# Layer-0 start-up: first chunk's layer norm rebuilt across the Scalar, Vector, GpSimd and Tensor engines

A Trainium2 kernel in raw Bass, reviewed for correctness before it was run.

## The reference

~~~python
import numpy as np
import jax
import jax.numpy as jnp
def _softmax(x, axis=-1):
    return jax.nn.softmax(x, axis=axis)
def _gelu(x):
    return jax.nn.gelu(x, approximate=True)
def _silu(x):
    return jax.nn.silu(x)
def _sigmoid(x):
    return jax.nn.sigmoid(x)
def _layernorm(x, axis=-1, eps=1e-05):
    m = jnp.mean(x, axis=axis, keepdims=True)
    v = jnp.var(x, axis=axis, keepdims=True)
    return (x - m) / jnp.sqrt(v + eps)
def _scatter_add(tgt, idx, src, axis=0):
    return tgt.at[idx].add(src)
def _segment_sum(src, seg, n):
    return jax.ops.segment_sum(src, seg, n)
kernel_name = 'mk_recurrent_d2_jaxref_r8_622134'
def setup_inputs(seed: int=0):
    np.random.seed(seed)
    _w = jnp.asarray
    def _L0_attn_setup():
        import jax, jax.numpy as jnp
        import numpy as np
        import math
        D_MODEL = 256
        D_STATE = 32
        R_MIN = 0.0
        R_MAX = 0.9
        MAX_PHASE = 6.283185307179586
        B_SZ = 4
        T_LEN = 256
        key = jax.random.key(seed)
        k_x, k_bre, k_bim, k_cre, k_cim = jax.random.split(key, 5)
        x = jax.random.normal(k_x, (B_SZ, T_LEN, D_MODEL), dtype=jnp.float32)
        u = np.linspace(0.0, 1.0, D_STATE, dtype=np.float64)
        mag_init = np.clip(R_MIN + (R_MAX - R_MIN) * u, 1e-06, 1.0 - 1e-06)
        nu_init = -np.log(mag_init)
        nu_log = jnp.asarray(np.log(np.clip(np.expm1(nu_init), 1e-06, None)), dtype=jnp.float32)
        theta_log = jnp.asarray(np.linspace(math.log(0.0001), math.log(MAX_PHASE), D_STATE), dtype=jnp.float32)
        B_re = jax.random.normal(k_bre, (D_STATE, D_MODEL), dtype=jnp.float32) / math.sqrt(D_MODEL)
        B_im = jax.random.normal(k_bim, (D_STATE, D_MODEL), dtype=jnp.float32) / math.sqrt(D_MODEL)
        C_re = jax.random.normal(k_cre, (D_MODEL, D_STATE), dtype=jnp.float32) / math.sqrt(D_STATE)
        C_im = jax.random.normal(k_cim, (D_MODEL, D_STATE), dtype=jnp.float32) / math.sqrt(D_STATE)
        D = jnp.ones((D_MODEL,), dtype=jnp.float32)
        return {'x': x, 'nu_log': nu_log, 'theta_log': theta_log, 'B_re': B_re, 'B_im': B_im, 'C_re': C_re, 'C_im': C_im, 'D': D}
    _L0_attn_in = _L0_attn_setup()
    def _L0_ffn_setup():
        import jax, jax.numpy as jnp
        import numpy as np
        L, N, E, H, K = (256, 8, 256, 1024, 8)
        key = jax.random.key(seed)
        ks = jax.random.split(key, 6)
        return {'x': jax.random.normal(ks[0], (L, N, E), dtype=jnp.float32), 'proj1': jax.random.normal(ks[1], (H, E), dtype=jnp.float32) * 0.02, 'proj1_bias': jax.random.normal(ks[2], (H,), dtype=jnp.float32) * 0.02, 'proj2': jax.random.normal(ks[3], (E, H), dtype=jnp.float32) * 0.02, 'proj2_bias': jax.random.normal(ks[4], (E,), dtype=jnp.float32) * 0.02, 'gate_w': jax.random.normal(ks[5], (E, K), dtype=jnp.float32)}
    _L0_ffn_in = _L0_ffn_setup()
    def _L1_attn_setup():
        import jax, jax.numpy as jnp
        import numpy as np
        D_MODEL = 256
        N_HEADS = 16
        QK_ROPE = 64
        QK_NOPE = 128
        KV_LORA = 64
        V_DIM = 128
        QK_DIM = QK_ROPE + QK_NOPE
        RMS_EPS = 1.1920928955078125e-07
        def apply_rope(x, base=10000.0):
            B, S, H, D = x.shape
            freqs = 1.0 / base ** (jnp.arange(0, D, 2, dtype=jnp.float32) / D)
            t = jnp.arange(S, dtype=jnp.float32)[:, None] * freqs[None, :]
            cos = jnp.cos(t)[None, :, None, :]
            sin = jnp.sin(t)[None, :, None, :]
            x1 = x[..., 0::2]
            x2 = x[..., 1::2]
            out = jnp.stack([x1 * cos - x2 * sin, x2 * cos + x1 * sin], axis=-1)
            return out.reshape(B, S, H, D).astype(x.dtype)
        key = jax.random.key(seed)
        ks = jax.random.split(key, 6)
        s = lambda fan_in: 1.0 / np.sqrt(fan_in)
        x = jax.random.normal(ks[0], (2, 256, D_MODEL), dtype=jnp.float32)
        Wq = jax.random.normal(ks[1], (D_MODEL, N_HEADS * QK_DIM), dtype=jnp.float32) * s(D_MODEL)
        Wkv_a = jax.random.normal(ks[2], (D_MODEL, KV_LORA + QK_ROPE), dtype=jnp.float32) * s(D_MODEL)
        kv_norm_w = jnp.ones((KV_LORA,), dtype=jnp.float32)
        Wkv_b = jax.random.normal(ks[3], (KV_LORA, N_HEADS * (QK_NOPE + V_DIM)), dtype=jnp.float32) * s(KV_LORA)
        Wo = jax.random.normal(ks[4], (N_HEADS * V_DIM, D_MODEL), dtype=jnp.float32) * s(N_HEADS * V_DIM)
        return {'x': x, 'Wq': Wq, 'Wkv_a': Wkv_a, 'kv_norm_w': kv_norm_w, 'Wkv_b': Wkv_b, 'Wo': Wo}
    _L1_attn_in = _L1_attn_setup()
    def _L1_ffn_setup():
        import jax, jax.numpy as jnp
        import numpy as np
        B, S, D_IN, D_OUT, E, R = (4, 256, 256, 256, 8, 16)
        SCALING = 32.0 / 16.0
        key = jax.random.key(seed)
        ks = jax.random.split(key, 7)
        return {'x': jax.random.normal(ks[0], (B, S, D_IN), jnp.float32), 'base_w': jax.random.normal(ks[1], (D_OUT, D_IN), jnp.float32) * 0.02, 'base_b': jax.random.normal(ks[2], (D_OUT,), jnp.float32) * 0.02, 'router_w': jax.random.normal(ks[3], (E, D_IN), jnp.float32) * 0.02, 'router_b': jax.random.normal(ks[4], (E,), jnp.float32) * 0.02, 'lora_A': jax.random.normal(ks[5], (E, D_IN, R), jnp.float32) * 0.02, 'lora_B': jax.random.normal(ks[6], (E, R, D_OUT), jnp.float32) * 0.02}
    _L1_ffn_in = _L1_ffn_setup()
    _d = {'L0_attn_x': _L0_attn_in['x'], 'L0_attn_nu_log': _L0_attn_in['nu_log'], 'L0_attn_theta_log': _L0_attn_in['theta_log'], 'L0_attn_B_re': _L0_attn_in['B_re'], 'L0_attn_B_im': _L0_attn_in['B_im'], 'L0_attn_C_re': _L0_attn_in['C_re'], 'L0_attn_C_im': _L0_attn_in['C_im'], 'L0_attn_D': _L0_attn_in['D'], 'L0_ffn_proj1': _L0_ffn_in['proj1'], 'L0_ffn_proj1_bias': _L0_ffn_in['proj1_bias'], 'L0_ffn_proj2': _L0_ffn_in['proj2'], 'L0_ffn_proj2_bias': _L0_ffn_in['proj2_bias'], 'L0_ffn_gate_w': _L0_ffn_in['gate_w'], 'L1_attn_Wq': _L1_attn_in['Wq'], 'L1_attn_Wkv_a': _L1_attn_in['Wkv_a'], 'L1_attn_kv_norm_w': _L1_attn_in['kv_norm_w'], 'L1_attn_Wkv_b': _L1_attn_in['Wkv_b'], 'L1_attn_Wo': _L1_attn_in['Wo'], 'L1_ffn_base_w': _L1_ffn_in['base_w'], 'L1_ffn_base_b': _L1_ffn_in['base_b'], 'L1_ffn_router_w': _L1_ffn_in['router_w'], 'L1_ffn_router_b': _L1_ffn_in['router_b'], 'L1_ffn_lora_A': _L1_ffn_in['lora_A'], 'L1_ffn_lora_B': _L1_ffn_in['lora_B']}
    _x0 = _d['L0_attn_x']
    _d['L0_attn_x'] = jax.random.normal(jax.random.fold_in(jax.random.key(seed), 1), (16, 256, 256), dtype=_x0.dtype)
    del _x0
    return _d
def reference(L0_attn_x, L0_attn_nu_log, L0_attn_theta_log, L0_attn_B_re, L0_attn_B_im, L0_attn_C_re, L0_attn_C_im, L0_attn_D, L0_ffn_proj1, L0_ffn_proj1_bias, L0_ffn_proj2, L0_ffn_proj2_bias, L0_ffn_gate_w, L1_attn_Wq, L1_attn_Wkv_a, L1_attn_kv_norm_w, L1_attn_Wkv_b, L1_attn_Wo, L1_ffn_base_w, L1_ffn_base_b, L1_ffn_router_w, L1_ffn_router_b, L1_ffn_lora_A, L1_ffn_lora_B):
    def _L0_attn_ref(x, nu_log, theta_log, B_re, B_im, C_re, C_im, D):
        import jax, jax.numpy as jnp
        import numpy as np
        import math
        D_MODEL = 256
        D_STATE = 32
        R_MIN = 0.0
        R_MAX = 0.9
        MAX_PHASE = 6.283185307179586
        B_SZ = 4
        T_LEN = 256
        nu = jax.nn.softplus(nu_log)
        mag = jnp.exp(-jnp.exp(nu))
        theta = jnp.exp(theta_log)
        A_re = mag * jnp.cos(theta)
        A_im = mag * jnp.sin(theta)
        gamma = jnp.sqrt(jnp.clip(1.0 - mag * mag, 0.0))
        gB_re = gamma[:, None] * B_re
        gB_im = gamma[:, None] * B_im
        Bu_re = jnp.einsum('btd,nd->btn', x, gB_re)
        Bu_im = jnp.einsum('btd,nd->btn', x, gB_im)
        def step(h, bu):
            h_re, h_im = h
            bu_re, bu_im = bu
            new_re = A_re * h_re - A_im * h_im + bu_re
            new_im = A_re * h_im + A_im * h_re + bu_im
            return ((new_re, new_im), (new_re, new_im))
        Bsz = x.shape[0]
        h0 = jnp.zeros((Bsz, A_re.shape[0]), dtype=x.dtype)
        _, (H_re, H_im) = jax.lax.scan(step, (h0, h0), (jnp.swapaxes(Bu_re, 0, 1), jnp.swapaxes(Bu_im, 0, 1)))
        H_re = jnp.swapaxes(H_re, 0, 1)
        H_im = jnp.swapaxes(H_im, 0, 1)
        y = jnp.einsum('btn,dn->btd', H_re, C_re) - jnp.einsum('btn,dn->btd', H_im, C_im) + D * x
        return y
    def _L0_ffn_ref(x, proj1, proj1_bias, proj2, proj2_bias, gate_w):
        import jax, jax.numpy as jnp
        import numpy as np
        L, N, E, H, K = (256, 8, 256, 1024, 8)
        dst = jnp.argmax(jnp.einsum('lne,ek->lnk', x, gate_w), axis=-1)
        h = jax.nn.gelu(jnp.einsum('lne,he->lnh', x, proj1) + proj1_bias, approximate=False)
        out = jnp.einsum('lnh,eh->lne', h, proj2) + proj2_bias
        del dst
        return out
    def _L1_attn_ref(x, Wq, Wkv_a, kv_norm_w, Wkv_b, Wo):
        import jax, jax.numpy as jnp
        import numpy as np
        D_MODEL = 256
        N_HEADS = 16
        QK_ROPE = 64
        QK_NOPE = 128
        KV_LORA = 64
        V_DIM = 128
        QK_DIM = QK_ROPE + QK_NOPE
        RMS_EPS = 1.1920928955078125e-07
        def apply_rope(x, base=10000.0):
            B, S, H, D = x.shape
            freqs = 1.0 / base ** (jnp.arange(0, D, 2, dtype=jnp.float32) / D)
            t = jnp.arange(S, dtype=jnp.float32)[:, None] * freqs[None, :]
            cos = jnp.cos(t)[None, :, None, :]
            sin = jnp.sin(t)[None, :, None, :]
            x1 = x[..., 0::2]
            x2 = x[..., 1::2]
            out = jnp.stack([x1 * cos - x2 * sin, x2 * cos + x1 * sin], axis=-1)
            return out.reshape(B, S, H, D).astype(x.dtype)
        B, S, _ = x.shape
        q = (x @ Wq).reshape(B, S, N_HEADS, QK_DIM)
        q_nope, q_rope = (q[..., :QK_NOPE], q[..., QK_NOPE:])
        q = jnp.concatenate([q_nope, apply_rope(q_rope)], axis=-1)
        kv = x @ Wkv_a
        c_kv, k_rope = (kv[..., :KV_LORA], kv[..., KV_LORA:])
        k_rope = apply_rope(k_rope.reshape(B, S, 1, QK_ROPE))
        c_kv = c_kv * jax.lax.rsqrt(jnp.mean(c_kv * c_kv, axis=-1, keepdims=True) + RMS_EPS) * kv_norm_w
        kv = (c_kv @ Wkv_b).reshape(B, S, N_HEADS, QK_NOPE + V_DIM)
        k_nope, v = (kv[..., :QK_NOPE], kv[..., QK_NOPE:])
        k = jnp.concatenate([k_nope, jnp.broadcast_to(k_rope, (B, S, N_HEADS, QK_ROPE))], axis=-1)
        scale = 1.0 / np.sqrt(QK_DIM)
        scores = jnp.einsum('bqhd,bkhd->bhqk', q, k) * scale
        mask = jnp.tril(jnp.ones((S, S), dtype=bool))
        scores = jnp.where(mask, scores, jnp.finfo(scores.dtype).min)
        attn = jax.nn.softmax(scores, axis=-1)
        out = jnp.einsum('bhqk,bkhd->bqhd', attn, v).reshape(B, S, N_HEADS * V_DIM)
        return out @ Wo
    def _L1_ffn_ref(x, base_w, base_b, router_w, router_b, lora_A, lora_B):
        import jax, jax.numpy as jnp
        import numpy as np
        B, S, D_IN, D_OUT, E, R = (4, 256, 256, 256, 8, 16)
        SCALING = 32.0 / 16.0
        b, s, d_in = x.shape
        n = b * s
        e = lora_A.shape[0]
        d_out = lora_B.shape[-1]
        result = jnp.einsum('bsd,od->bso', x, base_w) + base_b
        logits = jnp.einsum('bsd,ed->bse', x, router_w) + router_b
        probs = jax.nn.softmax(logits.astype(jnp.float32), axis=-1)
        top_vals, top_idx = jax.lax.top_k(probs, 2)
        top_vals = top_vals / jnp.sum(top_vals, axis=-1, keepdims=True)
        top_vals = top_vals.astype(x.dtype)
        flat_idx = top_idx.reshape(n, 2)
        flat_val = top_vals.reshape(n, 2)
        gate = jnp.zeros((n, e), x.dtype).at[jnp.arange(n)[:, None], flat_idx].set(flat_val)
        xf = x.reshape(n, d_in)
        mid = jnp.einsum('nd,edr->ner', xf, lora_A)
        mid = mid * gate[:, :, None]
        lora_out = jnp.einsum('ner,erd->nd', mid, lora_B)
        return result + SCALING * lora_out.reshape(b, s, d_out)
    x = L0_attn_x
    xn = _layernorm(x, axis=-1)
    s = _L0_attn_ref(xn, L0_attn_nu_log, L0_attn_theta_log, L0_attn_B_re, L0_attn_B_im, L0_attn_C_re, L0_attn_C_im, L0_attn_D)
    g = _silu(_L0_ffn_ref(xn, L0_ffn_proj1, L0_ffn_proj1_bias, L0_ffn_proj2, L0_ffn_proj2_bias, L0_ffn_gate_w))
    x = x + s * g
    xn = _layernorm(x, axis=-1)
    s = _L1_attn_ref(xn, L1_attn_Wq, L1_attn_Wkv_a, L1_attn_kv_norm_w, L1_attn_Wkv_b, L1_attn_Wo)
    g = _silu(_L1_ffn_ref(xn, L1_ffn_base_w, L1_ffn_base_b, L1_ffn_router_w, L1_ffn_router_b, L1_ffn_lora_A, L1_ffn_lora_B))
    x = x + s * g
    return x
_drawn_inputs = setup_inputs
def setup_inputs(seed=0):
    import zlib
    import numpy as np
    out = dict(_drawn_inputs(seed))
    spreads = {'L0_attn_D': (1.0, 0.6), 'L1_attn_kv_norm_w': (1.0, 0.6)}
    factors = {'L0_attn_nu_log': 4.553,
     'L0_attn_theta_log': 4.698,
     'L0_ffn_proj1_bias': 8.0,
     'L0_ffn_proj2_bias': 3.25,
     'L1_ffn_base_b': 8.0,
     'L1_ffn_router_w': 8.0,
     'L1_ffn_router_b': 8.0,
     'L1_ffn_lora_A': 8.0,
     'L1_ffn_lora_B': 8.0}
    for name, (base, spread) in spreads.items():
        noise = np.random.default_rng([zlib.crc32(name.encode()), seed]).standard_normal(out[name].shape)
        drawn = base * np.exp(spread * noise) if base else spread * noise
        out[name] = jnp.asarray(drawn.astype(out[name].dtype))
    for name, factor in factors.items():
        out[name] = (out[name] * factor).astype(out[name].dtype)
    return out
~~~

## The kernel before

This version passed the check below.

Parts that the change does not touch are left out, as marked.

~~~python
import math
from contextlib import ExitStack
import numpy as np
import concourse.bass as bass
from concourse import mybir
F32 = mybir.dt.float32
F32R = mybir.dt.float32r
I32 = mybir.dt.int32
ALU = mybir.AluOpType
ACT = mybir.ActivationFunctionType
AX = mybir.AxisListType
NB = 16
T = 256
D = 256
NH = 16
NT = NB * T // 128
NC = NB // 2
LN_EPS = 1e-5
RMS_EPS = 1.1920928955078125e-07
SCALE = 1.0 / float(np.sqrt(192))
BIG = 1e30
OFF_D, OFF_B2, OFF_BB, OFF_RB, OFF_KW, OFF_END = 0, 256, 512, 768, 776, 840
MAGIC = 12582912.0
LN2_HI, LN2_LO = 0.693145751953125, 1.42860682030941723212e-6
INV_LN2 = 1.4426950408889634
ORDER = (("W", 0, 0), ("M", 0, 1), ("M", 0, 0), ("W", 0, 1), ("M", 1, 0),
         ("T", None, 0), ("T", None, 1), ("M", 1, 1), ("W", 1, 1), ("W", 1, 0))
UNITS = 10
HALF_DONE = [1 + max(i for i, (_, of, _) in enumerate(ORDER) if of in (None, h)) for h in range(2)]
LAST_ORDER = (("M", 0, 1), ("M", 0, 0), ("M", 1, 0), ("T", None, 0), ("T", None, 1), ("M", 1, 1),
              ("W", 0, 0), ("W", 1, 1), ("W", 1, 0), ("W", 0, 1))
FIRST_DONE = 1 + max(i for i, (kind, _, _) in enumerate(LAST_ORDER) if kind != "W")
EARLY = 224
TOTAL = NB * UNITS
LAG_T, LAG_V, LAG_L = 4, 6, 6
LAG_O, LAG_R, LAG_C = (7, 8), (9, 10), (10, 11)
EVAC = ((0, 0), (0, 1), (1, 0), (1, 1))
Q_AT = {2: (1, 2), 3: (3, 0), 6: (5,), 7: (7,), 9: (6, 4)}
LAST_Q_AT = {2: (1, 2), 3: (3, 0), 6: (5, 7), 7: (6,), 9: (4,)}
Q0_AT = {}
LAST_LORA, LAST_SUM, LAST_SPREAD = 152, 153, 149
FIRST_LORA, FIRST_SUM = 5, 6
KV_AT, GATE_AT, SCALE_AT, NORM_AT, YN_AT = 1, 2, 6, 0, 4
TURN_AT, TM_AT, TK_AT, LORA_AT, MISC_AT = 6, 6, 8, 8, (8, 9)
GATE_REST, FIRST_REST = 9, 22
PRODUCT_AT = 5
TURN_FIRST = (5, 13, 20, 28, 36, 44, 52)
BU_AT = (7, 14, 20, 28, 36, 44, 52, 60)
SCAN_AT = (10, 14, 20, 28, 36, 44, 52, 60)
Y_AHEAD = {8 * c + 6: c for c in range(2, NC)}
Y_BEHIND = {12: (0, 0), 13: (0, 1), 16: (1, 0), 17: (1, 1), **{8 * c + 7: (c, 1) for c in range(2, NC)}}
L0_STEPS = 70
RING = 6
SEMAPHORES = (
    *[f"x{c}" for c in range(NC)], "x0b", "ident", "const", "nuth", *[f"wu{i}" for i in range(4)], "b1",
    "wd0", "wd1", "bt", "ct", "vec", "wqr",
    "wn0", "wn1", "wm", "wo0", "wo1", "tr", "out0", "out1", "c0", "c1",
    *[f"d{i}" for i in range(3)],
    "tx", "f1", "f2", "bu", "y", "wn_t", "wo_t", "ty", "mi_t", "tk", "tm", "q", "lo", "s", "pv", "o",
    "w1h", "w2h", "bh", "xth", "gelu", "hsh", "th0", "wrh", "wnh", "wmh", "lbh", "woh",
    "yth", "tab", "mi", "kt", "qn", "gx", "mt", "th1", "p", "oth",
    "zero", "w1l", "w2l", "bl", "xtl", "hsl", "bn", "ln", "xn0", "xn", "mg", "mag", "rot", "dx", "zz", "sy", "z0", "x1a", "x1b", "xo",
    "wrl", "wnl", "wml", "lbl", "mtl", "wol", "bn1", "yn", "ytl", "kv", "kvw", "gt", "gsub", "gf", "z1", "w1",
    "st", "mx", "r", "qa", "pt", "otl", "ob",
    "gated", "clean", "par", "cs", "nu", "rr", "rt", "fill", "rl", "lr", "kr", "kvr", "n", "qq", "nw", "rs", "oc", "kwk", "kwv",
)
class Waits:
    def __init__(self, e, sems):
        self.e = e
        self.sems = sems
        self.reached = {}
    def wait_ge(self, name, value):
        if value > self.reached.get(name, 0):
            self.e.wait_ge(self.sems[name], value)
            self.reached[name] = value
def queries_at(b, m):
    return (LAST_Q_AT if b == NB - 1 else Q_AT).get(m, ())
def lora_of(n):
    b, m = divmod(n, UNITS)
    if n == FIRST_LORA:
        return 0
    return NB - 1 if n == LAST_LORA else b + 1 if m == LORA_AT and b + 1 < NB - 1 else None
def sum_of(n):
    if n in (FIRST_SUM, LAST_SUM):
        return 0 if n == FIRST_SUM else NB - 1
    return None if n in (FIRST_LORA, LAST_LORA) else lora_of(n)
# ... lines 87 to 127 left out
ALL_BLOCKS, FIRST_BLOCKS, LAST_BLOCKS = (0, 8), (0, 6), (6, 8)
LAST = {
# ... lines 130 to 135 left out
LAG = {"V": (LAG_V, LAG_V), "L": (LAG_L, LAG_L), "O": LAG_O, "R": LAG_R, "C": LAG_C}
STEPS = max(LAST["C"][1]) + 1
# ... lines 138 to 143 left out
def build(nc, x, consts, rows, vecs, w1t, w2t, b1c, bt, ct, nuth, wqn, wkbt, wqr, wkva, wvbt, wo,
          baset, lorab, loraa, routert, out):
    ctx = ExitStack()
    with ctx:
        SEM = {name: ctx.enter_context(nc.semaphore(name)) for name in SEMAPHORES}
        def sb(name, shape, dt=F32, where=ctx):
            return where.enter_context(nc.sbuf_tensor(name, shape, dt))
        X = sb("X", [128, NT, D])
        CONST = sb("CONST", [128, 128 + 256 + 128 + 2])
# ... lines 153 to 158 left out
        VEC = sb("VEC", [128, OFF_END - OFF_BB])
# ... lines 160 to 166 left out
        LB = [sb(f"LB{i}", [128, D], F32R) for i in range(2)]
        MTL = sb("MTL", [128, 2, 128], F32R)
# ... lines 169 to 187 left out
        RR = sb("RR", [128, D], F32, l0)
        CS = sb("CS", [128, 2, T], F32, l0)
# ... lines 190 to 192 left out
        G = sb("G", [128, 2, T], F32, l0)
# ... lines 194 to 196 left out
        Z = [sb(f"Z{i}", [128, T], F32, l0) for i in range(2)]
# ... lines 198 to 213 left out
        ML = sb("ML", [128, 2, 264], F32, l1)
        MT = sb("MT", [128, 2, 128], F32R, l1)
# ... lines 216 to 223 left out
        KV = [sb("KV0", [128, 2, 128], F32, l1)]
        sb("gap2", [128, 448 - 72 - 20 - 256], F32, l1)
        KV.append(sb("KV1", [128, 2, 128], F32, l1))
        KT = [sb(f"KT{i}", [128, 2, T], F32, l1) for i in range(2)]
        TR = sb("TR", [128, 2, T], F32, l1)
        QT = sb("QT", [128, 3, 2, 8, 4, 32], F32, l1)
        QA = sb("QA", [128, 2, 2, 8, 2, 32], F32, l1)
        SM = [sb(f"SM{i}", [128, 512], F32, l1) for i in range(5)]
# ... lines 232 to 234 left out
        PT = sb("PT", [128, 4, 8, 8, 32], F32, l1)
        spare = [PT[:, i, 4:8, 0:4, :].rearrange("p k q c -> p k (q c)") for i in range(4)]
        C4 = spare[0:2]
        QB = PT[:, 1, :, :, :].rearrange("p a b c -> p (a b c)").rearrange("p (w j n g c) -> p w j n g c",
# ... lines 239 to 245 left out
        PS = ctx.enter_context(nc.psum_tensor("bank", [128, 8, 512], F32))
# ... lines 247 to 277 left out
        LR = lg[:, 0:64].rearrange("p (t k x) -> p t k x", t=2, k=4)
# ... lines 279 to 282 left out
        def turned_bank(c, k):
            return wbank if c == 0 and k else tbank
        def col(i, n=1):
            return par[:, i:i + n]
        def latent_pair(b, qt, pair):
# ... lines 288 to 327 left out
        def place(e, w, b, h, heads=range(4)):
            n = 2 * b + h
            w.wait_ge("qq", g_nth[2 * n + 1])
            qt_free(w, n)
            for i in heads:
# ... lines 333 to 339 left out
        def _(e):
            w = Waits(e, SEM)
            def load_x(c):
                e.dma_start(X[:, 4 * c:4 * c + 4, :].rearrange("p a b -> p (a b)"),
                            x[:, 4 * c * D:(4 * c + 4) * D]).then_inc(SEM[f"x{c}"], 16)
            e.dma_start(par[:, 0:2], nuth).then_inc(SEM["nuth"], 16)
            e.dma_start(X[:, 2:4, :].rearrange("p a b -> p (a b)"), x[:, 2 * D:4 * D]).then_inc(SEM["x0b"], 16)
            e.dma_start(CONST[:, 0:128], consts[:, 0:128]).then_inc(SEM["ident"], 16)
# ... lines 348 to 403 left out
            for n in range(STEPS + 2):
# ... lines 405 to 422 left out
                for qt in range(2):
                    if (d := due("C", n - 1, qt)) is not None:
                        k = 2 * d + qt
                        w.wait_ge("oc", k + 1)
                        e.dma_start(out[:, k * D:(k + 1) * D], fo[qt][:, :]).then_inc(SEM[f"out{qt}"], 16)
            e.wait_ge(SEM["out0"], 16 * NB)
            e.wait_ge(SEM["out1"], 16 * NB)
        @block.tensor
        def _(e):
            w = Waits(e, SEM)
            def three(dst, wh, wl, mh, ml, first, last, skip=False):
                for j, (a, b) in enumerate(((wl, mh), (wh, ml), (wh, mh))):
                    i = e.matmul(dst, a, b, start=(first and j == 0), stop=(last and j == 2),
                                 skip_group_check=skip)
                return i
            def x_ready(c, k=1):
                w.wait_ge("xth", 2 * c + k + 1)
                w.wait_ge("xtl", 2 * c + k + 1)
            def l0_turn(c, k):
                w.wait_ge("xn" if c else "xn0", c + 1)
                w.wait_ge("ident", 16)
                if c:
                    w.wait_ge("xth", 2 * c + k)
                    w.wait_ge("xtl", 2 * c + k)
                for j in range(4):
                    if j == 2:
                        w.wait_ge("xn", c + 1)
                    i = e.transpose(turned_bank(c, k)[:, 128 * j:128 * j + 128],
                                    xn[c % 3][:, j, 128 * k:128 * k + 128], ident)
                i.then_inc(SEM["tx"], 1)
            def l0_first():
                sl = slice(0, 128)
                w.wait_ge("w1h", 1)
                w.wait_ge("w1l", 1)
                for k in range(2):
                    w.wait_ge("xth", k + 1)
                    e.matmul(fbank[0][:, :], w1l[:, k, sl], xh[0][:, k, :], start=(k == 0), stop=False)
                    e.matmul(fbank[0][:, :], w1h[:, k, sl], xh[0][:, k, :], start=False, stop=False)
                for k in range(2):
                    w.wait_ge("xtl", k + 1)
                    i = e.matmul(fbank[0][:, :], w1h[:, k, sl], xl[0][:, k, :], start=False, stop=(k == 1))
                i.then_inc(SEM["f1"], 1)
            def l0_up(c, hb):
                g, q, sl = 8 * c + hb, c % 2, slice(128 * hb, 128 * hb + 128)
                w.wait_ge("w1h", hb // 2 + 1)
                w.wait_ge("w1l", hb // 2 + 1)
                w.wait_ge("gelu", g - 1)
                for k in range(2):
                    x_ready(c, k)
# ... lines 472 to 474 left out
            def l0_down(c, hb):
# ... lines 476 to 480 left out
                w.wait_ge("w2l", hb // 2 + 1)
                for half in range(2):
                    n = 2 * c + half
                    if hb == 0:
# ... lines 485 to 500 left out
            def l0_y(c, b):
                w.wait_ge("rr", 1)
                w.wait_ge("zz", 2 * c + b + 1)
                w.wait_ge("sy", 2 * c + b)
# ... lines 505 to 508 left out
            def w_nope(g, k):
                w.wait_ge("kwk", g + 1)
                w.wait_ge("wnh", 2 * g + k)
                w.wait_ge("wnl", 2 * g + k)
# ... lines 513 to 519 left out
            def w_o(g, i2):
                w.wait_ge("kwv", g + 1)
                w.wait_ge("wnh", 4)
                w.wait_ge("wnl", 4)
# ... lines 524 to 565 left out
            def l1_tk(b, bk):
                w.wait_ge("kvw", b + 1)
                w.wait_ge("kvr", b + 1)
                for j in range(2):
                    i = e.transpose(bk[:, 128 * j:128 * j + 128], KV[b % 2][:, j, :], ident)
                i.then_inc(SEM["tk"], 1)
            def l1_tm(b, bk):
                w.wait_ge("gated", b + 1)
                for j in range(2):
                    i = e.transpose(bk[:, 128 * j:128 * j + 128], ML[:, j, 128:256], ident)
# ... lines 576 to 612 left out
            def l1_s(n):
# ... lines 614 to 624 left out
                if kind == "T":
                    at = 0
                    Q = QT[:, both_halves(b), p, :, :, :]
# ... lines 628 to 634 left out
                else:
                    Q = QT[:, (2 * b + half) % 3, p, :, :, :]
# ... lines 637 to 640 left out
            def l1_pv(b, blocks, units):
                first, end = blocks
                C = C4[b % 2]
# ... lines 644 to 780 left out
        def _(e):
# ... lines 782 to 795 left out
            def l0_gelu(g):
# ... lines 797 to 800 left out
                e.activation(hs[g % 2][:, :], fbank[g % 2][:, :], ACT.Gelu,
                             bias=B1[:, g % 8:g % 8 + 1]).then_inc(SEM["gelu"], 1)
                w.wait_ge("gelu", g + 1)
                w.wait_ge("f2", 2 * (g - 2))
                e.activation(hh[g % 3][:, :], hs[g % 2][:, :], ACT.Copy).then_inc(SEM["hsh"], 1)
            def l0_tanh(c, b):
                sl = slice(2 * b, 2 * b + 2)
                w.wait_ge("z0", 2 * c + b + 1)
                w.wait_ge("x1a", 2 * c + b - 1)
                e.activation(th0[:, sl, :], z0[:, sl, :], ACT.Tanh, scale=0.5).then_inc(SEM["th0"], 1)
            def rotated_tables():
                w.wait_ge("cs", 1)
                w.wait_ge("mag", 1)
                e.activation(tci[:, :], tc, ACT.Copy, scale=col(6)).then_inc(SEM["tab"], 1)
                e.activation(tsi[:, :], tsn, ACT.Copy, scale=col(7)).then_inc(SEM["tab"], 1)
            def b_high():
                w.wait_ge("bt", 16)
# ... lines 818 to 822 left out
            def rope_high(k):
                w.wait_ge("wqr", 16)
                e.activation(wq_hi[:, k, :, 128:256], wrs[:, k, :, :], ACT.Copy,
                             scale=-SCALE).then_inc(SEM["wrh"], 1)
            def nope_high(g, k):
                w.wait_ge("wn_t", 2 * g + k + 1)
                e.activation(wq_hi[:, k, 4 * g:4 * g + 4, 0:128], wbank[:, :].rearrange("p (q n) -> p q n", q=4),
                             ACT.Copy, scale=-SCALE).then_inc(SEM["wnh"], 1)
            def o_high(g, i2):
                rows_ = slice(4 * g + 2 * i2, 4 * g + 2 * i2 + 2)
# ... lines 833 to 849 left out
            def misc(b, t, bk):
# ... lines 851 to 854 left out
                w.wait_ge("kvw", b)
                w.wait_ge("kvr", b)
                e.activation(ML[:, t, :], bk[:, 0:264], ACT.Copy).then_inc(SEM["mi"], 1)
            def keys(b, bk):
                K = KT[b % 3]
# ... lines 860 to 889 left out
            def gate_tanh(b):
# ... lines 891 to 893 left out
                else:
                    w.wait_ge("ob", 2 * (b - 2) + 2)
                e.activation(w1b[b % 2][:, :, :], z1[:, :, :], ACT.Tanh, scale=0.5).then_inc(SEM["th1"], 1)
            def exps(n):
                M, S = SM[n % 5], st_b[n % 4]
# ... lines 899 to 913 left out
            def normed(b):
                w.wait_ge("rs", b + 1 if b > 1 else 1)
                w.wait_ge("ty", b - 1)
                if b < 2:
                    w.wait_ge("xo", 12)
                else:
                    after_weights(w)
                for i in range(2):
                    to = 2 * b + i if b < 2 else 2 + i
                    j = e.activation(normed_rows(b)[:, i, :], X[:, 2 * b + i, :], ACT.Identity,
                                     bias=rs1[:, 5, to:to + 1], scale=rs1[:, 4, to:to + 1])
                j.then_inc(SEM["yn"], 1)
            def weighed(b):
                w.wait_ge("rs", b + 2)
                if b == 0:
                    after_weights(w)
                elif b == 1:
                    after_up(w)
                else:
                    w.wait_ge("tk", b - 1)
                    w.wait_ge(f"c{b % 2}", 256 * ((b - 2) // 2 + 1))
                for t in range(2):
                    j = e.activation(KV[b % 2][:, t, 0:64], ML[:, t, 0:64], ACT.Copy, scale=rs1[:, 4, t:t + 1])
                j.then_inc(SEM["kvw"], 1)
            e.dma_start(X[:, 0:2, :].rearrange("p a b -> p (a b)"), x[:, 0:2 * D]).then_inc(SEM["x0"], 16)
            w.wait_ge("par", 1)
            e.activation(trig[:, 15, 0:1], tsn[:, 0:1], ACT.Gelu)
            w1_high(0)
            x_high(0, 0)
            x_high(0, 1)
            for g in range(L0_STEPS):
                c, r = divmod(g - 10, 8)
                if r == 0 and 2 <= c < NC:
                    l0_tanh(c, 0)
                    l0_tanh(c, 1)
                if g == 57:
                    misc(0, 0, wbank)
                if g == 59:
                    misc(0, 1, wbank)
                if g == 64:
                    gate_exp(0)
                if g == 5:
                    b_high()
                if g in (0, 2, 4):
                    w1_high(1 + g // 2)
                if g == 65:
                    mids(0, wbank)
                if g == 55:
                    y_high(0, wbank)
# ... lines 963 to 1052 left out
        def _(e):
            w = Waits(e, SEM)
            count = {"bn": 0, "ln": 0, "mg": 0, "rot": 0, "bn1": 0, "kv": 0, "gt": 0}
            def took(name, k=1):
                count[name] += k
                w.wait_ge(name, count[name])
            def rsqrt(name, v, eps, t, ti):
                full, y, a, half = t[:, 0, :], t[:, 4, :], t[:, 1, :], t[:, 3, :]
                e.tensor_scalar(half, v, eps, -0.5, ALU.add, ALU.mult).then_inc(SEM[name], 1)
                e.tensor_scalar(full, v, eps, None, ALU.add).then_inc(SEM[name], 1)
                took(name, 2)
# ... lines 1064 to 1067 left out
                for n in range(3):
                    dst = t[:, 2, :] if n == 0 else full if n == 1 else y
                    e.tensor_tensor(a, src, src, ALU.mult).then_inc(SEM[name], 1)
                    took(name)
                    e.tensor_tensor(a, a, half, ALU.mult).then_inc(SEM[name], 1)
                    took(name)
                    yield
# ... lines 1075 to 1077 left out
                    yield
            def l0_stats(c):
                stats, means, _, _ = norm_buffers(c)
                w.wait_ge(f"x{c}", 16)
                if c != 3:
                    w.wait_ge("xn", c)
                for i in range(4):
                    if c == 0 and i == 2:
                        w.wait_ge("x0b", 16)
                    j = e.bn_stats(stats[:, i, :], X[:, 4 * c + i, :])
                j.then_inc(SEM["bn"], 1)
                took("bn")
                for i in range(4):
                    j = e.bn_aggr(means[:, i, :], stats[:, i, :])
                j.then_inc(SEM["bn"], 1)
                count["bn"] += 1
            def l0_normed(c):
                _, means, roots, _ = norm_buffers(c)
                if c > 1:
                    w.wait_ge("rl", c - 1)
                w.wait_ge("xo", 2 * (c - 2))
                for i in range(4):
                    j = e.tensor_scalar(xn[c % 3][:, i, :], X[:, 4 * c + i, :], means[:, i, 0:1], roots[:, 4, i:i + 1],
                                        ALU.subtract, ALU.mult)
                    if c == 0 and i == 1:
                        j.then_inc(SEM["xn0"], 1)
                j.then_inc(SEM["xn"], 1)
            def l0_norm(c):
                l0_stats(c)
                w.wait_ge("bn", count["bn"])
                yield
                yield from rsqrt("ln", mv0[:, :, 1], LN_EPS, rs0, ri0[:, :])
                l0_normed(c)
            def magnitude():
                u, r, k, q, mag, gamma = col(4), col(26), col(27), col(28), col(5), col(6)
                two = pari[:, 2:3]
                chain = SEM["mg"]
                w.wait_ge("nu", 1)
                e.tensor_scalar(u, col(2), 1.0, -1.0, ALU.add, ALU.mult).then_inc(chain, 1)
                took("mg")
                e.tensor_scalar(r, u, -87.0, 88.0, ALU.max, ALU.min).then_inc(chain, 1)
                took("mg")
                e.tensor_scalar(k, r, INV_LN2, MAGIC, ALU.mult, ALU.add).then_inc(chain, 1)
                took("mg")
                yield
                e.tensor_scalar(k, k, MAGIC, None, ALU.subtract).then_inc(chain, 1)
                took("mg")
                e.tensor_scalar(two, k, 8388608.0, 1065353216.0, ALU.mult, ALU.add).then_inc(chain, 1)
                e.scalar_tensor_tensor(r, k, -LN2_HI, r, ALU.mult, ALU.add).then_inc(chain, 1)
                took("mg", 2)
                e.scalar_tensor_tensor(r, k, -LN2_LO, r, ALU.mult, ALU.add).then_inc(chain, 1)
                took("mg")
# ... lines 1130 to 1152 left out
                w.wait_ge("const", 16)
                e.tensor_tensor(col(7), gamma, sgn, ALU.mult).then_inc(SEM["mag"], 1)
            def w1_low(n):
                sl = slice(256 * n, 256 * n + 256)
# ... lines 1157 to 1190 left out
            def scan(c):
# ... lines 1192 to 1194 left out
                w.wait_ge("zz", 2 * c)
                w.wait_ge("rot", count["rot"])
                for b in range(2):
                    r, s = slice(64 * b, 64 * b + 64), slice(256 * b, 256 * b + 256)
# ... lines 1199 to 1211 left out
            def skip(c, b):
                s0 = xn[c % 3][:, 2 * b:2 * b + 2, :]
                w.wait_ge("xn", c + 1)
                w.wait_ge("vec", 32)
                w.wait_ge("tx", 2 * c + 2)
# ... lines 1217 to 1265 left out
            def l1_norm(b):
                w.wait_ge("xo", 2 * (b // 2) + 2)
                w.wait_ge("rs", b if b > 1 else 0)
                for i in range(2):
                    j = e.bn_stats(st1[:, 2 * (b == 1) + i, :], X[:, 2 * b + i, :])
# ... lines 1271 to 1288 left out
            def l1_kv(b):
# ... lines 1290 to 1292 left out
                took("kv")
                w.wait_ge("rs", b + 1 if b else 0)
                e.tensor_reduce(lv[:, 0, :], sq[:, :, :], AX.X, ALU.add).then_inc(SEM["kv"], 1)
                count["kv"] += 1
            def l1_gate(b):
                rb = VEC[:, OFF_RB - OFF_BB:OFF_RB - OFF_BB + 8].unsqueeze(1).broadcast_to([128, 2, 8])
                w.wait_ge("mi", 2 * b + 2)
                if b == 0:
                    after_weights(w)
                w.wait_ge("fill", 1)
                e.tensor_tensor(LR[:, :, 0, :], ML[:, :, 256:264], rb, ALU.add).then_inc(SEM["gt"], 1)
                took("gt")
# ... lines 1305 to 1315 left out
                yield
                w.wait_ge("gated", b)
                for t in range(2):
                    j = e.tensor_scalar(ex[:, t, :, :], LR[:, t, 0:4:2, :], top[:, t, 0:1], None, ALU.subtract)
# ... lines 1320 to 1322 left out
                G = ex[:, :, 0, :]
# ... lines 1324 to 1328 left out
                yield
                e.reciprocal(lv[:, 6, :], lv[:, 5, :]).then_inc(SEM["gt"], 1)
                took("gt")
                e.scalar_tensor_tensor(G, G, 2.0, lv[:, 6, :].unsqueeze(2).broadcast_to([128, 2, 8]), ALU.mult,
# ... lines 1333 to 1351 left out
            def turn_queries(b, g):
# ... lines 1353 to 1364 left out
                A = turned_to(b, g // 2)
# ... lines 1366 to 1372 left out
            def most(n):
                bk, M, S = sbank[n % 2], SM[n % 5], st_b[n % 4]
                w.wait_ge("s", n + 1)
                if n < 5:
                    w.wait_ge("clean", n + 1)
                w.wait_ge("pt", n - 4)
                w.wait_ge("n", n - 3)
# ... lines 1380 to 1394 left out
            def inverse(n):
                k, S = len(tiles(n)), st_b[n % 4]
                w.wait_ge("p", n + 1)
                e.reciprocal(S[:, 2, 0:k], S[:, 1, 0:k]).then_inc(SEM["r"], 1)
            def turn_weights(n):
                b, kind, h, p = unit(n)
                M = SM[n % 5]
# ... lines 1402 to 1425 left out
                w.wait_ge("pv", b + 1 + (b == NB - 1 and qt))
                for pair in range(2):
                    w.wait_ge("o", 2 * (b - 1) + qt + 1)
                    w.wait_ge("oth", 4 * b + EVAC.index((qt, pair)) + 1)
                    e.tensor_tensor(by_head(ol[qt], pair), latent_pair(b, qt, pair),
                                    by_head(oh[qt], pair).bitcast(F32), ALU.subtract).then_inc(SEM["otl"], 1)
            def gated_out(k):
                w.wait_ge("o", k + 1)
                w.wait_ge("w1", k // 2 + 1)
                if k < 2:
                    after_l0(w)
                else:
                    w.wait_ge(f"out{k % 2}", 16 * (k // 2))
                half = slice(2 * (k % 2), 2 * (k % 2) + 2)
                e.scalar_tensor_tensor(fo[k % 2][:, :].rearrange("p (j n) -> p j n", j=2),
                                       jof("o", k)[:, 0:256].rearrange("p (j n) -> p j n", j=2), 0.5,
                                       w1b[k // 2 % 2][:, half, :], ALU.mult, ALU.mult).then_inc(SEM["ob"], 1)
            def go(thread, steps=1000):
                for _ in range(steps):
                    next(thread, None)
            e.memset(hs[0][:, 0:256], 0.0).then_inc(SEM["zero"], 1)
            go(l0_norm(0))
            w1_low(0)
            x_low(0, 0)
            x_low(0, 1)
            gate = norm = make = iter(())
            def first_steps(g):
                if g == 10:
                    l0_stats(3)
                if g in (12, 13, 16, 18):
                    states_out(*{12: (0, 0), 13: (0, 1), 16: (1, 0), 18: (1, 1)}[g])
                if g == 14:
                    l0_gate(0, 1)
                if g == 17:
                    l0_sum(1)
                h_low(g)
                if g == 10:
                    go(make)
                    scan(0)
                if g == 11:
                    l0_normed(2)
                if g == 12:
                    skip(0, 1)
# ... lines 1469 to 1627 left out
        def _(e):
            w = Waits(e, SEM)
            done = [0]
            def ts(dst, src, a, b, o1, o2=ALU.bypass, free=False):
                if not free:
                    w.wait_ge("par", done[0])
                e.tensor_scalar(dst, src, a, b, o1, o2).then_inc(SEM["par"], 1)
                done[0] += 1
            def tt(dst, a, b, o, free=False):
                if not free:
                    w.wait_ge("par", done[0])
                e.tensor_tensor(dst, a, b, o).then_inc(SEM["par"], 1)
                done[0] += 1
            def exact_exp(src, dst, sem):
                k, r, r1, q, q1, two = col(8), col(9), col(10), col(11), col(12), pari[:, 0:1]
                ts(r, src, -87.0, 88.0, ALU.max, ALU.min)
                ts(k, r, INV_LN2, MAGIC, ALU.mult, ALU.add)
                ts(k, k, MAGIC, None, ALU.subtract)
                ts(r1, k, -LN2_HI, r, ALU.mult, ALU.add)
                ts(two, k, 8388608.0, 1065353216.0, ALU.mult, ALU.add, free=True)
                ts(r, k, -LN2_LO, r1, ALU.mult, ALU.add)
                ts(q, r, 1.0 / 5040, 1.0 / 720, ALU.mult, ALU.add)
                for f in (1.0 / 120, 1.0 / 24, 1.0 / 6, 0.5, 1.0, 1.0):
                    ts(q1, q, r, f, ALU.mult, ALU.add)
                    q, q1 = q1, q
                w.wait_ge("par", done[0])
                i = e.tensor_scalar(dst, q, two.bitcast(F32), 1.0, ALU.mult, ALU.mult)
                if sem is None:
                    i.then_inc(SEM["par"], 1)
                    done[0] += 1
                else:
                    i.then_inc(SEM[sem], 1)
            def turns(k, r):
                ts(k, r, 0.15915494309189535, MAGIC, ALU.mult, ALU.add)
                ts(k, k, MAGIC, None, ALU.subtract)
            PARTS = (6.28125, 0.0019340515136718750, 1.2556659146932927e-06)
            PI = 3.1415925
            r8, ab, v8, p8 = col(32, 8), col(40, 8), col(48, 8), col(16, 8)
            for i in range(8):
                j = e.memset(col(16 + i), float(2 ** i))
            e.memset(tc[:, 0:1], 1.0)
            e.memset(tsn[:, 0:1], 0.0).then_inc(SEM["par"], 1)
            done[0] += 1
            ODD, EVEN, SUMS, PAIRS = (trig[:, i:i + n, :] for i, n in ((0, 3), (3, 3), (6, 4), (10, 2)))
            q1, q2, q4 = (trig[:, i, :] for i in (12, 13, 14))
            for k in range(7):
                at = SUMS[:, 3, :] if k == 6 else (ODD if k % 2 else EVEN)[:, k // 2, :]
                e.memset(at[:, 0:8], float((-1) ** k / math.factorial(2 * k + 1)))
                i = e.memset(at[:, 8:16], float((-1) ** k / math.factorial(2 * k)))
            i.then_inc(SEM["par"], 1)
            done[0] += 1
            w.wait_ge("nuth", 16)
            exact_exp(col(1), col(3), None)
            turns(col(24), col(3))
            a0, a1 = col(3), col(25)
            for part in PARTS:
                ts(a1, col(24), -part, a0, ALU.mult, ALU.add)
                a0, a1 = a1, a0
            ts(r8, p8, a0, 1.0, ALU.mult, ALU.mult)
            turns(ab, r8)
            for part in PARTS:
                ts(v8, ab, part, None, ALU.mult)
                tt(r8, r8, v8, ALU.subtract)
            ts(r8, r8, PI, -PI, ALU.min, ALU.max)
            exact_exp(col(0), col(2), "nu")
            s8, c8, v8 = col(48, 8), col(56, 8), col(40, 8)
            ts(ab, r8, 0.5, None, ALU.mult)
            both = ab.unsqueeze(1).broadcast_to([128, 2, 8])
# ... lines 1696 to 1709 left out
            for i in range(8):
# ... lines 1711 to 1714 left out
                if i < 7:
                    tt(CS[:, :, n:2 * n], CS[:, :, n:2 * n], G[:, :, 0:n], ALU.add)
            w.wait_ge("par", done[0])
            e.tensor_tensor(CS[:, :, 128:256], CS[:, :, 128:256], G[:, :, 0:128], ALU.add).then_inc(SEM["cs"], 1)
            w.wait_ge("const", 16)
            w.wait_ge("ct", 16)
            e.tensor_scalar(RR[:, :], RR[:, :], sgnc, 1.0, ALU.mult, ALU.mult).then_inc(SEM["rr"], 1)
            def rope_tables():
                w.wait_ge("const", 16)
                for q in range(2):
                    for j in range(2):
                        e.tensor_copy(rope_c[:, q, j, :], cosT[q])
                        i = e.tensor_scalar(rope_s[:, q, j, :], sinT[q], 1.0 if j == 0 else -1.0, 1.0, ALU.mult,
                                            ALU.mult)
                i.then_inc(SEM["rt"], 1)
            rooted = [0]
            def then(i):
                i.then_inc(SEM["lr"], 1)
                rooted[0] += 1
                w.wait_ge("lr", rooted[0])
            def l0_roots(c):
                _, means, roots, guess = norm_buffers(c)
                full, a, y0, half, y = (roots[:, i, :] for i in range(5))
                w.wait_ge("bn", 2 * c + 2)
                if c != 3:
                    w.wait_ge("xn", c)
                then(e.tensor_scalar(full, means[:, :, 1], LN_EPS, None, ALU.add))
                then(e.tensor_scalar(half, full, -0.5, None, ALU.mult))
                then(e.tensor_scalar(guess[:, :], full.bitcast(I32), -0.5, 1597463007.0, ALU.mult, ALU.add))
                src = guess[:, :].bitcast(F32)
                for dst in (y0, full, y):
# ... lines 1746 to 1749 left out
                    if dst is y:
                        last.then_inc(SEM["rl"], 1)
                    else:
                        then(last)
                    src = dst
            krs = [0]
            def weigh_factors(what, g):
                w.wait_ge("vec", 32)
                w.wait_ge(f"w{'n' if what == 'kwk' else 'o'}{g}", 32)
                f = stk[:, g, :].rearrange("p (h k) -> p h k", h=8)
                kw = VEC[:, OFF_KW - OFF_BB:OFF_KW - OFF_BB + 64].unsqueeze(1).broadcast_to([128, 8, 64])
                e.tensor_tensor(f, f, kw, ALU.mult).then_inc(SEM[what], 1)
            def key_turn(b):
                r = ML[:, :, 64:128].rearrange("p t (j n) -> p t j n", j=2)
                w.wait_ge("mi", 2 * b + 2)
                w.wait_ge("rt", 1)
                w.wait_ge("kvr", b)
                if b == 0:
                    after_weights(w)
                e.tensor_tensor(kr[:, 0:2, :, :], r, rope_c[:, :, :, :], ALU.mult).then_inc(SEM["kr"], 1)
                e.tensor_tensor(kr[:, 2:4, :, :], r, rope_s[:, :, :, :], ALU.mult).then_inc(SEM["kr"], 1)
                krs[0] += 2
                w.wait_ge("kr", krs[0])
                if b == 1:
                    after_up(w)
                elif b:
                    w.wait_ge("tk", b - 1)
                for j in range(2):
                    i = e.tensor_tensor(KV[b % 2][:, :, 64 + 32 * j:96 + 32 * j], kr[:, 0:2, j, :],
                                        kr[:, 2:4, 1 - j, :], ALU.add)
                i.then_inc(SEM["kvr"], 1)
            def gate_product(b):
                a = ML[:, :, 128:256].rearrange("p t (x r) -> p t x r", x=8)
                w.wait_ge("gf", b + 1)
                e.tensor_tensor(a, a, ex[:, :, 0, :].unsqueeze(3).broadcast_to([128, 2, 8, 16]),
                                ALU.mult).then_inc(SEM["gated"], 1)
            def queries_sum(b, g):
                A = turned_to(b, g // 2)[:, :, :, :, g % 2, :]
                w.wait_ge("qa", g_nth[4 * b + g])
                e.tensor_tensor(A[:, 0, 0, :, :], A[:, 0, 0, :, :], A[:, 1, 1, :, :], ALU.subtract)
                e.tensor_tensor(A[:, 0, 1, :, :], A[:, 0, 1, :, :], A[:, 1, 0, :, :], ALU.add).then_inc(SEM["qq"], 1)
            def normalise(n):
                P, S = SM[n % 5], st_b[n % 4]
# ... lines 1793 to 1795 left out
                i.then_inc(SEM["n"], 1)
            def clean():
                after_mlp(w)
                for i in range(5):
                    e.memset(SM[i][:, :], 0.0).then_inc(SEM["clean"], 1)
            steps = [0]
            def ended(i):
                i.then_inc(SEM["nw"], 1)
                steps[0] += 1
                w.wait_ge("nw", steps[0])
            def factors(j):
                full, half, a, y = rs1[:, 0, :], rs1[:, 1, :], rs1[:, 2, :], rs1[:, 4, :]
# ... lines 1808 to 1824 left out
                for n in range(3):
# ... lines 1826 to 1830 left out
                    if n == 2 and j in (1, NB):
                        last.then_inc(SEM["rs"], 1)
                        return
                    ended(last)
# ... lines 1835 to 1840 left out
                yield
            def go(thread, k):
                for _ in range(k):
                    next(thread, None)
            def residual(k):
                w.wait_ge("ob", k + 1)
                e.tensor_tensor(fo[k % 2][:, :], fo[k % 2][:, :], X[:, k, :], ALU.add).then_inc(SEM["oc"], 1)
            chain = iter(())
            for g in range(L0_STEPS):
# ... lines 1850 to 1860 left out
                if g == 48:
                    after_weights(w)
                    e.memset(LR[:, :, 1, :], 3e38).then_inc(SEM["fill"], 1)
                if g == 18:
                    weigh_factors("kwk", 0)
# ... lines 1866 to 1924 left out
def kernel(**inputs):
# ... lines 1926 to 1942 left out
    arrays = {
# ... lines 1944 to 1946 left out
        "vecs": np.tile(vecs[None, :], (128, 1)),
# ... lines 1948 to 1952 left out
        "nuth": np.tile(nuth, (4, 1)),
# ... lines 1954 to 1967 left out
    for name, v in arrays.items():
        v = np.ascontiguousarray(v)
        feeds[f"in_{name}"] = v
        args.append(nc.dram_tensor(f"in_{name}", v.shape, mybir.dt.from_np(v.dtype),
                                   kind="ExternalInput").ap())
    args.append(nc.dram_tensor("out_0", (128, NT * D), F32, kind="ExternalOutput").ap())
# ... lines 1974 to 1978 left out
~~~

## The change

The first chunk's layer norm is on the start-up path, so the change shortens its inverse square root. The Scalar engine produces `sqrt(var + eps)` from its table, and the Vector engine takes a reciprocal and one Newton step in place of the integer guess with three steps. The fourth row block of that chunk is normalised on the Scalar engine as `scale * x + bias` while the Vector engine does the other three. Three new semaphores, `root`, `minus` and `xn3`, carry the hand-offs.

~~~diff
--- before.py
+++ after.py
@@ -61,9 +61,9 @@
     "yth", "tab", "mi", "kt", "qn", "gx", "mt", "th1", "p", "oth",
     "zero", "w1l", "w2l", "bl", "xtl", "hsl", "bn", "ln", "xn0", "xn", "mg", "mag", "rot", "dx", "zz", "sy", "z0", "x1a", "x1b", "xo",
     "wrl", "wnl", "wml", "lbl", "mtl", "wol", "bn1", "yn", "ytl", "kv", "kvw", "gt", "gsub", "gf", "z1", "w1",
     "st", "mx", "r", "qa", "pt", "otl", "ob",
-    "gated", "clean", "par", "cs", "nu", "rr", "rt", "fill", "rl", "lr", "kr", "kvr", "n", "qq", "nw", "rs", "oc", "kwk", "kwv",
+    "root", "minus", "xn3", "gated", "clean", "par", "cs", "nu", "rr", "rt", "fill", "rl", "lr", "kr", "kvr", "n", "qq", "nw", "rs", "oc", "kwk", "kwv",
 )
 class Waits:
     def __init__(self, e, sems):
         self.e = e
@@ -446,8 +446,10 @@
                     w.wait_ge("xtl", 2 * c + k)
                 for j in range(4):
                     if j == 2:
                         w.wait_ge("xn", c + 1)
+                    if j == 3:
+                        w.wait_ge("xn3", 1)
                     i = e.transpose(turned_bank(c, k)[:, 128 * j:128 * j + 128],
                                     xn[c % 3][:, j, 128 * k:128 * k + 128], ident)
                 i.then_inc(SEM["tx"], 1)
             def l0_first():
@@ -936,9 +938,15 @@
                     j = e.activation(KV[b % 2][:, t, 0:64], ML[:, t, 0:64], ACT.Copy, scale=rs1[:, 4, t:t + 1])
                 j.then_inc(SEM["kvw"], 1)
             e.dma_start(X[:, 0:2, :].rearrange("p a b -> p (a b)"), x[:, 0:2 * D]).then_inc(SEM["x0"], 16)
             w.wait_ge("par", 1)
+            e.activation(trig[:, 15, 0:1], col(13), ACT.Sqrt, bias=col(13))
+            w.wait_ge("bn", 2)
+            e.activation(rs0[:, 2, :], mv0[:, :, 1], ACT.Sqrt, bias=col(13)).then_inc(SEM["root"], 1)
             e.activation(trig[:, 15, 0:1], tsn[:, 0:1], ACT.Gelu)
+            w.wait_ge("minus", 1)
+            e.activation(xn[0][:, 3, :], X[:, 3, :], ACT.Identity, bias=rs0[:, 1, 3:4],
+                         scale=rs0[:, 4, 3:4]).then_inc(SEM["xn3"], 1)
             w1_high(0)
             x_high(0, 0)
             x_high(0, 1)
             for g in range(L0_STEPS):
@@ -1095,17 +1103,35 @@
                 _, means, roots, _ = norm_buffers(c)
                 if c > 1:
                     w.wait_ge("rl", c - 1)
                 w.wait_ge("xo", 2 * (c - 2))
-                for i in range(4):
+                for i in range(4 if c else 3):
                     j = e.tensor_scalar(xn[c % 3][:, i, :], X[:, 4 * c + i, :], means[:, i, 0:1], roots[:, 4, i:i + 1],
                                         ALU.subtract, ALU.mult)
                     if c == 0 and i == 1:
                         j.then_inc(SEM["xn0"], 1)
                 j.then_inc(SEM["xn"], 1)
+            def first_norm():
+                half, root, a, rough, y = (rs0[:, i, :] for i in (3, 2, 1, 0, 4))
+                l0_stats(0)
+                w.wait_ge("bn", count["bn"])
+                e.tensor_scalar(half, mv0[:, :, 1], LN_EPS, -0.5, ALU.add, ALU.mult).then_inc(SEM["ln"], 1)
+                w.wait_ge("root", 1)
+                e.reciprocal(rough, root).then_inc(SEM["ln"], 1)
+                took("ln", 2)
+                e.tensor_tensor(a, rough, rough, ALU.mult).then_inc(SEM["ln"], 1)
+                took("ln")
+                e.tensor_tensor(a, a, half, ALU.mult).then_inc(SEM["ln"], 1)
+                took("ln")
+                e.scalar_tensor_tensor(y, a, 1.5, rough, ALU.add, ALU.mult).then_inc(SEM["ln"], 1)
+                took("ln")
+                e.scalar_tensor_tensor(a[:, 3:4], mv0[:, 3, 0:1], -1.0, y[:, 3:4], ALU.mult,
+                                       ALU.mult).then_inc(SEM["minus"], 1)
+                l0_normed(0)
             def l0_norm(c):
                 l0_stats(c)
                 w.wait_ge("bn", count["bn"])
+                w.wait_ge("xn3", 1)
                 yield
                 yield from rsqrt("ln", mv0[:, :, 1], LN_EPS, rs0, ri0[:, :])
                 l0_normed(c)
             def magnitude():
@@ -1443,9 +1469,9 @@
             def go(thread, steps=1000):
                 for _ in range(steps):
                     next(thread, None)
             e.memset(hs[0][:, 0:256], 0.0).then_inc(SEM["zero"], 1)
-            go(l0_norm(0))
+            first_norm()
             w1_low(0)
             x_low(0, 0)
             x_low(0, 1)
             gate = norm = make = iter(())
@@ -1664,8 +1690,9 @@
             PI = 3.1415925
             r8, ab, v8, p8 = col(32, 8), col(40, 8), col(48, 8), col(16, 8)
             for i in range(8):
                 j = e.memset(col(16 + i), float(2 ** i))
+            e.memset(col(13), LN_EPS)
             e.memset(tc[:, 0:1], 1.0)
             e.memset(tsn[:, 0:1], 0.0).then_inc(SEM["par"], 1)
             done[0] += 1
             ODD, EVEN, SUMS, PAIRS = (trig[:, i:i + n, :] for i, n in ((0, 3), (3, 3), (6, 4), (10, 2)))
~~~

## The check

The check is the build for the chip, then a run in the instruction-level simulator with its race detector on. The run must end, and the outputs must be finite and agree with the reference within bounds. The ways it can end:

A. it passes
B. a data race: two accesses to the same memory (SBUF, PSUM or DRAM) that nothing orders, a PSUM bank conflict among them
C. a semaphore race: a wait that different increments can meet, or an increment or clear that is not ordered with a wait and can change what the wait sees
D. deadlock or hang: instructions wait on each other for ever, whether the build finds the cycle, the simulator stops, or the run times out
E. NaN or inf turns up in an output or on the way
F. wrong values: finite, but they differ from the reference by more than the check allows
G. a read of memory that was never written or still holds another tile's data, or an access out of bounds
H. the build refuses the kernel: no space, an operand or instruction that the hardware rules do not allow, or a check of the builder such as low-precision accumulation
I. the chip stops the program with an error

## The review, before the run

**Hand-off chain, Vector to Scalar and back.** `l0_stats(0)` increments `bn` once after `bn_stats` and once after the last `bn_aggr`. The Scalar engine's `w.wait_ge("bn", 2)` therefore sees a complete `mv0`. It writes `rs0[:, 2, :]` and raises `root`; the Vector engine waits on `root` before `e.reciprocal(rough, root)`. Meanwhile the Vector engine writes only `rs0[:, 3, :]`, which is disjoint.

No cycle: the Scalar engine issues the `x0` DMA before it waits. GpSimd raises `par` without waiting for anything. `bn` reaches 2 before the Vector engine waits on `root`.

**Same-engine reads after writes.** In `first_norm`, `half` and `rough` give two `ln` increments and are closed by `took("ln", 2)`. Each of the next three instructions is followed by `took("ln")`. The `minus` instruction overwrites `a[:, 3:4]` only after `y`, its last reader, has completed.

**Row 3 on the Scalar engine.** It waits on `minus`, which follows the completed `y`, so bias and scale are both ready. `X[:, 3, :]` arrives under `x0b`; the Vector engine waited for that in `l0_stats`, so the order is inherited through `minus`.

**Consumers of `xn[0][:, 3, :]`.** `xn` now rises after row 2. The transposes add `if j == 3: w.wait_ge("xn3", 1)`. `skip(0, 1)` waits for `tx` at 2, which implies both transposes and therefore `xn3`. The rewrite at `c == 3` is on the Vector engine, which waited for `xn3` in `l0_norm`.

**Reuse of `rs0` and `mv0`.** `l0_stats(1)` waits for `xn` at 1 before overwriting `mv0`; the Scalar read of `mv0` ended before `root`. `rsqrt` for chunk 1 runs after `w.wait_ge("xn3", 1)`, so the bias and scale columns are no longer being read. `rl` is awaited as `c - 1` for `c > 1`, so GpSimd roots should start at chunk 2. `l0_roots(2)` then waits for `xn` at 2, behind the same wait.

**Counts.** `xn0` is raised at `i == 1` and `xn` at `i == 2`, still one each for chunk 0. `root`, `minus` and `xn3` are each raised once and awaited at 1. `ln` is tracked by `count`, so fewer increments do no harm in the visible code. The semaphore list grows from 136 to 139, below the 256 on the core, of which some are reserved.

**`col(13)`.** The memset precedes the `tsn` memset that raises `par`. The version before the change relies on the same last-memset signal for `col(16)` to `col(23)`. Visible scratch uses columns 0 to 12, 16 to 28 and 32 to 63, so 13 looks free. A later Vector write there would in any case come after `root`.

**Numerics.** `half = -0.5(v + eps)`, `a = half * rough²` and `y = (a + 1.5) * rough` form the correct Newton step. The Trainium skill's ScalarE page gives 58 ULP measured for Sqrt on [1, 2); squaring a relative error near 7e-6 leaves it below fp32 rounding. `bias = -mean * rstd` with Identity equals `(x - mean) * rstd`. The simulator's input to Sqrt is positive.

**Build.** Identity with column bias and scale is already used in `normed`. The strided `mv0[:, :, 1]` is a plain [128, 4] operand. No new tile is allocated.

**Least trusted place.** Both warm-up activations write `trig[:, 15, 0:1]`: the new Sqrt one and the old Gelu one. Nothing the Scalar engine waits on between them is raised by its own completion. This is a write after write on one in-order engine, with no reader of the cell in view. It is harmless to values. It fails only if the race detector demands a semaphore even for that pair. The author waits for own-engine reuse elsewhere (`w.wait_ge("kvr", b)` before `kr`), so the risk is not zero.

Chances: A 0.73, B 0.16, C 0.01, D 0.02, E 0.01, F 0.03, G 0.01, H 0.02, I 0.01.

Forecast: A

## The result

The version failed with a data race.

~~~text
RaceCondition: Single-core race (core 0)
WRITE(trig) without proper synchronization with prior op WRITE(trig) which is Activation instruction #2, but this WRITE is only synchronized with Activation instructions through #0.
Prior Instruction I-7821 : ACT Activation wait:S[par]>=1 out=[dt.float32@trig_set+240:[[256, 128], [1, 1]]] in=[dt.float32@par_set+13:[[64, 128], [1, 1]], dt.float32@par_set+13:[[64, 128], [1, 1]], 1, 0] func=ActivationFunctionType.Sqrt 
Current Instruction I-7824 : ACT Activation out=[dt.float32@trig_set+240:[[256, 128], [1, 1]]] in=[dt.float32@CS_set+256:[[512, 128], [1, 1]], 0, 1, 0] func=ActivationFunctionType.Gelu 
~~~

## The repair

A later version passed the same check. Against the failing version:

~~~diff
--- before.py
+++ after.py
@@ -933,19 +933,19 @@
                     after_up(w)
                 else:
                     w.wait_ge("tk", b - 1)
                     w.wait_ge(f"c{b % 2}", 256 * ((b - 2) // 2 + 1))
                 for t in range(2):
                     j = e.activation(KV[b % 2][:, t, 0:64], ML[:, t, 0:64], ACT.Copy, scale=rs1[:, 4, t:t + 1])
                 j.then_inc(SEM["kvw"], 1)
             e.dma_start(X[:, 0:2, :].rearrange("p a b -> p (a b)"), x[:, 0:2 * D]).then_inc(SEM["x0"], 16)
             w.wait_ge("par", 1)
-            e.activation(trig[:, 15, 0:1], col(13), ACT.Sqrt, bias=col(13))
+            e.activation(col(14), col(13), ACT.Sqrt, bias=col(13))
             w.wait_ge("bn", 2)
             e.activation(rs0[:, 2, :], mv0[:, :, 1], ACT.Sqrt, bias=col(13)).then_inc(SEM["root"], 1)
             e.activation(trig[:, 15, 0:1], tsn[:, 0:1], ACT.Gelu)
             w.wait_ge("minus", 1)
             e.activation(xn[0][:, 3, :], X[:, 3, :], ACT.Identity, bias=rs0[:, 1, 3:4],
                          scale=rs0[:, 4, 3:4]).then_inc(SEM["xn3"], 1)
             w1_high(0)
             x_high(0, 0)
             x_high(0, 1)
~~~

## Why

**The fault.** The change adds a warm-up activation ahead of the existing one, and both write the same word:

- `e.activation(trig[:, 15, 0:1], col(13), ACT.Sqrt, bias=col(13))`
- `e.activation(trig[:, 15, 0:1], tsn[:, 0:1], ACT.Gelu)`

The operands in the tool message identify these two lines. `trig` has rows of 16 words, as `at[:, 0:8]` and `at[:, 8:16]` show, so row 15 starts at 15 × 16 = 240, which is `trig_set+240`. `par_set+13` is `col(13)`. `CS_set+256` goes with `tsn[:, 0:1]`.

**Why nothing orders them.** On the Scalar engine the order of issue is as follows.

1. `w.wait_ge("par", 1)`, raised by GpSimd.
2. The Sqrt into `trig[:, 15, 0:1]`, which carries no `then_inc`.
3. `w.wait_ge("bn", 2)`, raised by the Vector engine after `bn_stats` and `bn_aggr`. Those depend on the input DMAs and not on the Sqrt.
4. The Sqrt into `rs0[:, 2, :]`, which raises `root`. The Scalar engine does not wait for `root`.
5. The Gelu into `trig[:, 15, 0:1]`, printed in the message with no wait.

No wait between steps 2 and 5 rests on a completion of the first Sqrt. The detector therefore reports that the Gelu "is only synchronized with Activation instructions through #0", while the earlier write is "Activation instruction #2". Program order on the Scalar engine did not count for it as an order between these two writes. In the version before the change the Gelu was the only writer of that word in the printed code, so no such pair is visible there.

**The repair.** One line differs: the warm-up Sqrt now writes `col(14)`. The two warm-ups no longer share a byte, so no order between them is needed. In the printed code no other instruction writes or reads `col(14)`: `exact_exp` uses columns 0 to 3 and 8 to 12, the memset takes 13, and the powers of two start at 16. The repair removes the overlap itself, so it cures the reported hazard and does not merely hide it. It adds no semaphore, and the two activations remain unordered.

The rest of the change stayed as it was and passed the same check: the semaphores `root`, `minus` and `xn3`, the Newton step, the row on the Scalar engine and the rewritten waits.

Another repair would be `w.wait_ge("root", 1)` on the Scalar engine before the Gelu. The increment of the second Sqrt would then cover the first, in the way that `j.then_inc(...)` on the last instruction of a loop covers the earlier ones elsewhere in the kernel. This is not run, and it would stall the Scalar engine for a completion that the Gelu does not need.

**Not settled.** What the #0 in the message stands for is not shown. Whether the omitted lines use row 15 of `trig` is not visible either.

## On a chip

Probably only the checker objects: in the printed code no instruction reads `trig[:, 15, 0:1]`, so whichever write lands last changes no result, and the Trainium skill's PSUM page calls the Scalar engine's queue strict FIFO. The skill's VectorE page does measure stale data between back-to-back instructions of one engine, but for a read after a write; two writes in a row are not measured, and nothing was run on a chip.

## The review in hindsight

The review found the exact pair and said that "Nothing the Scalar engine waits on between them is raised by its own completion". It still forecast A, with 0.16 on B.

What went wrong is the weight given to "This is a write after write on one in-order engine, with no reader of the cell in view. It is harmless to values." Nothing printed contradicts that about the values, but the check asks whether anything orders two accesses to the same memory, and a missing reader does not answer that. The review left open whether the detector "demands a semaphore even for that pair".

The code pointed to the answer. `l0_gelu` raises `gelu` and then executes `w.wait_ge("gelu", g + 1)` on the same engine before reading `hs`. `ts` and `tt` wait for `par` at `done[0]` unless called with `free=True`, and `took` makes the Vector engine wait for its own increments. A file that pays for such waits on these three engines does not rely on program order there, though most of these waits guard a read after a write. The new pair had no such wait.

The other findings stood: the hand-offs, counts, numerics and the free `col(13)` all survived in the repaired version.

## What to carry to other kernels

When a change adds a second throw-away instruction, such as a table warm-up, check whether its dummy output is already the dummy output of another. The race detector counted two writes by the Scalar engine to one word, with no wait between them that covers the first, as a race even though nothing printed reads that word. On the Scalar, Vector and GpSimd engines, give each dummy write its own scratch word that no other instruction uses, or put between the two writes an explicit drain or a wait for a completion that covers the earlier write. Judge such a pair by the waits and explicit drains between the two instructions, whatever the values would be.
